# A change to a kernel

A Trainium2 kernel in raw Bass. Each change is traced through the code before it is run; then its result is given, and at the end why.

## The kernel

This version passes the check below. Parts that the changes do not touch are left out, as marked.

~~~python
from contextlib import ExitStack
import concourse.bass as bass
from concourse import mybir
F32 = mybir.dt.float32
F16 = mybir.dt.float16
BF16 = mybir.dt.bfloat16
I32 = mybir.dt.int32
I8 = mybir.dt.int8
ALU = mybir.AluOpType
ACT = mybir.ActivationFunctionType
AX_X = mybir.AxisListType.X
P = 128
# ... lines 13 to 43 left out
def vit_block(nc, x, log_dt, B, inv_A_real, A_imag, wq, wk, wv, wo, w8, wscale, bias, consts, out):
    NB, H, N, _ = x.shape
    L = out.shape[2]
    NA = L // P
    HALF = L // 2
    HEADS, HD = 32, 32
    WAVES = HEADS // 4
    HC = 8
# ... lines 52 to 54 left out
    with ExitStack() as ctx:
        def sb(name, shape, dt=F32, c=ctx):
            return c.enter_context(nc.sbuf_tensor(name, shape, dt))
        def sem(name):
            return ctx.enter_context(nc.semaphore(name))
# ... lines 60 to 68 left out
        consts_in = sem("consts_in")
        wh = sb("wh", [P, 4, NA, L], F16)
        wl = sb("wl", [P, 4, NA, L], F16)
# ... lines 72 to 84 left out
        w_in = [[sem(f"w_in{place}{j}") for j in range(NA)] for place in range(2)]
        chain_w = sem("chain_w")
        max_rdy, all_rdy, scale_rdy = sem("max_rdy"), sem("all_rdy"), sem("scale_rdy")
        wt_full, wt_high, wt_taken = sem("wt_full"), sem("wt_high"), sem("wt_taken")
# ... lines 89 to 94 left out
        TURNS = 2 * NA
# ... lines 96 to 98 left out
        def weights_turned(pe, bank, tiles, g):
# ... lines 100 to 103 left out
            for j in range(4):
                last = pe.transpose(bank[:, j], tiles[4 * hf + j][:, k * P:(k + 1) * P], ident)
            last.then_inc(wt_full, 1)
# ... lines 107 to 134 left out
        with ExitStack() as s12:
            def tb(name, shape, dt=F32, c=s12):
                return c.enter_context(nc.sbuf_tensor(name, shape, dt))
# ... lines 138 to 149 left out
            with ExitStack() as s1:
                params_in, x_in = sem("params_in"), sem("x_in")
                chain_s, dup_rdy, uw_rdy = sem("chain_s"), sem("dup_rdy"), sem("uw_rdy")
                small_act, small_rdy = sem("small_act"), sem("small_rdy")
                tr_full, tr_taken = sem("tr_full"), sem("tr_taken")
# ... lines 155 to 171 left out
                ps_t = s1.enter_context(nc.psum_tensor("ps_t", [P, 4, 4, P], F32))
# ... lines 173 to 200 left out
                def _(pool):
# ... lines 202 to 239 left out
                    for a in range(NA):
                        pool.tensor_scalar(ang1[:, 0, a], s(14), float(a), None, ALU.mult)
                        pool.tensor_scalar(ang1[:, 1, a], s(14), float(a), 0.25, ALU.mult, ALU.add)
                        last = pool.tensor_scalar(mg1[:, a], decay, float(P * a), None, ALU.mult)
# ... lines 244 to 266 left out
                    pool.tensor_tensor(s(22), s(1), s(0), ALU.add).then_inc(small_rdy, 1)
                @block.vector
                def _(dve):
# ... lines 270 to 274 left out
                    def largest(m, part=range(NA)):
                        for j in part:
                            last = tile_largest(dve, m, mx[:, m], tile(m, j), j)
# ... lines 278 to 282 left out
                    def low(m, part=range(TURNS)):
# ... lines 284 to 286 left out
                    def factors():
# ... lines 288 to 294 left out
                        for r in range(2):
                            last = dve.tensor_tensor(g1[:, r], ang1[:, 1 - r], mg1, ALU.mult)
# ... lines 297 to 320 left out
                def _(act):
# ... lines 322 to 331 left out
                    for part in range(2):
                        for row in range(2):
                            act.activation(xd[:, part, :, :, row], xn[:, :, :, part], ACT.Copy).then_inc(dup_rdy, 1)
# ... lines 335 to 346 left out
                def _(pe):
                    def row_group(g):
# ... lines 349 to 351 left out
                        for t in range(a, b):
                            last = pe.transpose(ps_t[:, g % 4, t - a], source(t), ident)
                        last.then_inc(tr_full, 1)
# ... lines 355 to 368 left out
            with ExitStack() as s2:
                turn_rdy, expo_rdy = sem("turn_rdy"), sem("expo_rdy")
                ang_rdy, rnd_rdy, sin_rdy = sem("ang_rdy"), sem("rnd_rdy"), sem("sin_rdy")
                mag_rdy, f2_rdy = sem("mag_rdy"), sem("f2_rdy")
                f1a_rdy, f1b_rdy = sem("f1a_rdy"), sem("f1b_rdy")
                k_full, k_taken = sem("k_full"), sem("k_taken")
                k_stored = [sem("k_stored0"), sem("k_stored1")]
                step_in = sem("step_in")
# ... lines 377 to 427 left out
                def _(dve):
                    def angles(q):
# ... lines 430 to 433 left out
                        dve.tensor_scalar(rnd, a, quarter, ROUND, ALU.add, ALU.add).then_inc(rnd_rdy, 1)
# ... lines 435 to 455 left out
                def _(act):
                    def magnitudes(q):
                        if q >= 2 * QUAD:
                            act.wait_ge(k_full, (q - 2 * QUAD + 1) * GP)
                        for h in range(HC):
                            last = act.activation(mag(q)[:, h], steps, ACT.Exp, scale=decay_row[:, q * HC + h:q * HC + h + 1])
                        last.then_inc(mag_rdy, 1)
# ... lines 463 to 486 left out
                def _(pe):
                    for q in range(NCH):
# ... lines 489 to 491 left out
                        for h in range(HC):
# ... lines 493 to 497 left out
                            last = pe.matmul(o, f1b[:, q % 2, h].rearrange("p c a -> p (c a)"), mag(q)[:, h], start=False, stop=True)
                            if h % 4 == 3:
                                last.then_inc(k_full, 1)
        kl = sb("kl", [P, L])
        hb = sb("hb", [P, L])
        tmp = sb("tmp", [P, L])
# ... lines 504 to 519 left out
        wsc, bia = sb("wsc", [P, L]), sb("bia", [P, L])
        negmax = sb("negmax", [P, WAVES, 4])
        rden = sb("rden", [P, 2, 4])
        coef = sb("coef", [P, 5])
        st = sb("st", [P, 2, 20])
        quant = sb("quant", [P, 3])
        pj = ctx.enter_context(nc.psum_tensor("pj", [P, 2, HALF], F32))
        sc = ctx.enter_context(nc.psum_tensor("sc", [P, 4, 4, P], F32))
        ops = ctx.enter_context(nc.psum_tensor("ops", [P, 2, 4, P], F32))
        rows_in, ready3, coef_rdy = sem("rows_in"), sem("ready3"), sem("coef_rdy")
        kl_in, h_in, stored = sem("kl_in"), sem("h_in"), sem("stored")
        dch, pch = sem("dch"), sem("pch")
        stats_rdy, root_rdy = [sem("stats1"), sem("stats2")], [sem("root1"), sem("root2")]
        sum1, sum2 = sem("sum1"), sem("sum2")
        masked, den_rdy = sem("masked"), sem("den_rdy")
        x_rdy, x_high, x_low, x_turned = sem("x_rdy"), sem("x_high"), sem("x_low"), sem("x_turned")
        q_full, q_sin, q_rot = sem("q_full"), sem("q_sin"), sem("q_rot")
        q_high, q_low, q_turned = sem("q_high"), sem("q_low"), sem("q_turned")
        k_full3, k_sin, k_rot = sem("k_full3"), sem("k_sin"), sem("k_rot")
        k_high, k_low, k_turned = sem("k_high"), sem("k_low"), sem("k_turned")
        v_full, v_high, v_low = sem("v_full"), sem("v_high"), sem("v_low")
        s_full, max_found, max_taken, p_rdy = sem("s_full"), sem("max_found"), sem("max_taken"), sem("p_rdy")
        ph_rdy, pl_rdy = sem("ph_rdy"), sem("pl_rdy")
        p_turned = [sem("p_turned0"), sem("p_turned1")]
        pv_full, o_normed = sem("pv_full"), sem("o_normed")
        o_high, o_low, o_turned = sem("o_high"), sem("o_low"), [sem("o_turned0"), sem("o_turned1")]
        op_full, op_taken = sem("op_full"), sem("op_taken")
        x2_rdy, hbias_rdy, q8_rdy, q8_turned = sem("x2_rdy"), sem("hbias_rdy"), sem("q8_rdy"), sem("q8_turned")
        f_full, f_taken, out_rdy = sem("f_full"), sem("f_taken"), sem("out_rdy")
        def need(eng, s, value):
            if value > 0:
                eng.wait_ge(s, value)
        def head(w, j):
            return 16 * (w // 4) + 4 * j + w % 4
        def hs_(t, hf):
            return t[:, hf * HALF:(hf + 1) * HALF]
        def attends(b):
# ... lines 557 to 562 stand in the diff
        w8_words = [wo_tiles[j].bitcast(I32).rearrange("p (k c) -> p k c", c=L // 4) for j in (0, 1)]
        w8_in, w8_rdy, chain_o = sem("w8_in"), sem("w8_rdy"), sem("chain_o")
        O_TURNS = range(3 * TURNS, 4 * TURNS)
        o_mx, o_top, o_all = rden[:].rearrange("p w j -> p (w j)"), negmax[:, 0, 0:1], negmax[:, 1, 0:1]
# ... lines 567 to 570 left out
        block = ctx.enter_context(nc.Block())
        @block.sync
        def _(sp):
            def load_kernel(b):
# ... lines 575 to 585 stand in the diff
                sp.dma_start_transpose(xt[:].rearrange("p r k t -> p (r k) t"),
                                       xs[:].rearrange("p r n -> p (r n)")).then_inc(x_turned, 16)
            def queries_turned(b, hf):
                sp.wait_ge(q_low, 2 * b + hf + 1)
                need(sp, s_full, 2 * b + hf - 1)
                sp.dma_start_transpose(qt[:, hf].rearrange("p r k t -> p (r k) t"),
                                       qs[:, 0].rearrange("p r n -> p (r n)")).then_inc(q_turned, 16)
            def keys_turned(b, hf):
                sp.wait_ge(k_low, 2 * b + hf + 1)
                need(sp, s_full, 2 * b + hf - 1)
                sp.dma_start_transpose(kt[:, hf].rearrange("p r k t -> p (r k) t"),
                                       qs[:, 1].rearrange("p r n -> p (r n)")).then_inc(k_turned, 16)
            def probabilities_turned(b, w):
                g = WAVES * b + w
                sp.wait_ge(pl_rdy, g + 1)
                need(sp, pv_full, g - 1)
                sp.dma_start_transpose(pt[:, g % 2].rearrange("p r j t -> p (r j) t"),
                                       psp[:, g % 2].rearrange("p r n -> p (r n)")).then_inc(p_turned[g % 2], 16)
            def outputs_turned(b, hf):
                sp.wait_ge(o_low, 2 * b + hf + 1)
                need(sp, op_full, 2 * b)
                sp.dma_start_transpose(ot[:, hf].rearrange("p r k t -> p (r k) t"),
                                       osp[:, hf].rearrange("p r n -> p (r n)")).then_inc(o_turned[hf], 16)
            def quantised_turned(b):
                sp.wait_ge(q8_rdy, b + 1)
                need(sp, f_full, 2 * b)
                sp.dma_start_transpose(q8t[:], q8).then_inc(q8_turned, 16)
# ... lines 613 to 617 left out
            for hf in range(2):
                queries_turned(0, hf)
                keys_turned(0, hf)
            sp.wait_ge(wt_full, 4 * TURNS)
            for n, words in enumerate(w8_words):
# ... lines 623 to 665 stand in the diff
                shrink, top = ((minus_xhalf, x3halves), (minus_half, three_halves))[which]
                todo = ((variance, variance, eps, ALU.add), (root, variance, minus_half, ALU.pow),
                        (half, variance, shrink, ALU.mult), (poly, root, root, ALU.mult),
                        (poly, poly, half, ALU.mult), (poly, poly, top, ALU.add))
                for step in todo:
                    pool.tensor_tensor(*step).then_inc(pch, 1)
                    roots[0] += 1
                    pool.wait_ge(pch, roots[0])
                pool.tensor_tensor(st[:, which, 19:20], root, poly, ALU.mult).then_inc(root_rdy[which], 1)
            def low(out_, full, high, high_rdy, count, done):
                pool.wait_ge(high_rdy, count)
                pool.tensor_tensor(out_, full, high, ALU.subtract).then_inc(done, 1)
            def normed_low(b):
                low(xs[:, 1], kl[:], xs[:, 0], x_high, b + 1, x_low)
            def queries_low(b, hf):
                low(qs[:, 0, 1], qr[:, 0], qs[:, 0, 0], q_high, 2 * b + hf + 1, q_low)
            def keys_low(b, hf):
                low(qs[:, 1, 1], qr[:, 1], qs[:, 1, 0], k_high, 2 * b + hf + 1, k_low)
            def outputs_low(b, hf):
                low(osp[:, hf, 1], hs_(o[:].rearrange("p h d -> p (h d)"), hf), osp[:, hf, 0], o_high, 2 * b + hf + 1, o_low)
            def probabilities_low(b, w):
                g = WAVES * b + w
                low(psp[:, g % 2, 1], pr[:, g % 2].rearrange("p j t -> p (j t)"), psp[:, g % 2, 0], ph_rdy, g + 1, pl_rdy)
            def weights8(n):
                pool.wait_ge(w8_in, 32)
                pool.tensor_copy(wf[:, 4 * n:4 * n + 4].rearrange("p k n -> p (k n)"),
                                 w8_words[n].rearrange("p k c -> p (k c)").bitcast(I8)).then_inc(w8_rdy, 1)
            inverse_root(0, 0)
            normed_low(0)
            over_partitions(pool, 3, o_all, o_top)
# ... lines 696 to 731 stand in the diff
                last = dve.bn_stats(st[:, which, 6 * hf:6 * hf + 6], hs_(src, hf))
                if hf:
                    last.then_inc((sum1, sum2)[which], 1)
                    dve.wait_ge((sum1, sum2)[which], b + 1)
                    dve.bn_aggr(st[:, which, 12:14], st[:, which, 0:12]).then_inc(stats_rdy[which], 1)
            def normed(b, which, dst, src):
                dve.wait_ge(root_rdy[which], b + 1)
                return dve.tensor_scalar(dst, src, st[:, which, 12:13], st[:, which, 19:20], ALU.subtract, ALU.mult)
            def kernel_statistics(b):
                dve.wait_ge(kl_in, 16 * (b + 1))
                for hf in range(2):
                    half_statistics(b, 0, kl, hf)
            def kernel_normed(b):
                normed(b, 0, kl[:], kl[:]).then_inc(x_rdy, 1)
            def residual(b, hf):
# ... lines 747 to 758 stand in the diff
            def row_largest(b):
                dve.wait_ge(x2_rdy, b + 1)
                linked(dve.tensor_reduce(quant[:, 0:1], tmp[:], AX_X, ALU.max, apply_absolute_value=True), 5 * b + 1)
            def quantise(b):
                linked(dve.tensor_scalar(quant[:, 1:2], quant[:, 0:1], 1.0 / 127.0, None, ALU.mult), 5 * b + 2)
                linked(dve.tensor_scalar(quant[:, 2:3], quant[:, 1:2], 1e-12, None, ALU.max), 5 * b + 3)
                linked(dve.reciprocal(quant[:, 2:3], quant[:, 2:3]), 5 * b + 4)
                linked(dve.tensor_scalar(tmp[:], tmp[:], quant[:, 2:3], ROUND, ALU.mult, ALU.add), 5 * b + 5)
                dve.wait_ge(o_turned[1], 16 * (b + 1))
                dve.tensor_scalar(q8, tmp[:], ROUND, None, ALU.subtract).then_inc(q8_rdy, 1)
            def values_low(b, hf):
                dve.wait_ge(v_high, 2 * b + hf + 1)
                hh = slice(16 * hf, 16 * hf + 16)
                dve.scalar_tensor_tensor(out=vl[:, hh], in0=pj[:, 1 - hf].rearrange("p (j d) -> p j d", d=HD), scalar=V_SHIFT / X_SCALE,
                                         in1=vh[:, hh, 0:HD], op0=ALU.mult, op1=ALU.subtract).then_inc(v_low, 1)
            def rotate(bank, c, dst, done):
                s3, t3, d3 = (a.rearrange("p (m r) -> p m r", r=2) for a in (pj[:, bank], sinp[:], dst))
                dve.scalar_tensor_tensor(out=d3[:, :, 0], in0=s3[:, :, 0], scalar=c, in1=t3[:, :, 1],
                                         op0=ALU.mult, op1=ALU.subtract)
                dve.scalar_tensor_tensor(out=d3[:, :, 1], in0=s3[:, :, 1], scalar=c, in1=t3[:, :, 0],
                                         op0=ALU.mult, op1=ALU.add).then_inc(done, 1)
            def queries_rotated(b, hf):
                dve.wait_ge(q_sin, 2 * b + hf + 1)
                need(dve, q_low, 2 * b + hf)
                rotate(1 - hf, coef[:, 0:1], qr[:, 0], q_rot)
            def keys_rotated(b, hf):
                dve.wait_ge(k_sin, 2 * b + hf + 1)
                need(dve, k_low, 2 * b + hf)
                rotate(hf, coef[:, 2:3], qr[:, 1], k_rot)
            def maxima(b, w):
                g = WAVES * b + w
                dve.wait_ge(s_full, 2 * b + w // 4 + 1)
                s4 = sc[:, w % 4]
                dve.tensor_tensor(s4, s4, mask.unsqueeze(1).to_broadcast([P, 4, P]), ALU.add).then_inc(masked, 1)
                dve.wait_ge(masked, g + 1)
                dve.tensor_reduce(negmax[:, w], s4, AX_X, ALU.max, negate=True).then_inc(max_found, 1)
                dve.wait_ge(max_found, g + 1)
                dve.tensor_scalar(negmax[:, w], negmax[:, w], P_BIAS, None, ALU.add).then_inc(max_taken, 1)
            def normalise(b, w):
                g = WAVES * b + w
                dve.wait_ge(pv_full, g + 1)
                need(dve, o_low, 2 * (b - 1) + w // 4 + 1)
                res = ops[:, g % 2].rearrange("p k t -> p (k t)")[:, 0:4 * (HD + 1)].rearrange("p (j d) -> p j d", d=HD + 1)
                dve.reciprocal(rden[:, g % 2], res[:, :, HD]).then_inc(den_rdy, 1)
                dve.wait_ge(den_rdy, g + 1)
                dve.tensor_tensor(o[:, head(w, 0):head(w, 3) + 1:4], res[:, :, 0:HD],
                                  rden[:, g % 2].unsqueeze(2).to_broadcast([P, 4, HD]), ALU.mult).then_inc(o_normed, 1)
            def ffn_out(b, hf):
                dve.wait_ge(f_full, 2 * b + hf + 1)
                dve.scalar_tensor_tensor(out=hs_(tmp, hf), in0=pj[:, hf], scalar=quant[:, 1:2], in1=hs_(wsc, hf),
                                         op0=ALU.mult, op1=ALU.mult).then_inc(f_taken, 1)
# ... lines 810 to 816 stand in the diff
                for r, t in enumerate((cosine, sine)):
                    dve.tensor_scalar(coef[:, 2 * m + r:2 * m + r + 1], t, unscale[:, m:m + 1], sc_,
                                      ALU.mult, ALU.mult).then_inc(coef_rdy, 1)
# ... lines 820 to 830 left out
            queries_rotated(0, 0)
            for j in range(NA // 2, NA):
                last = tile_largest(dve, 3, o_mx, wo_tiles[j], j)
            chain(last)
            tiles_largest(dve, 3, o_top, o_mx)
            keys_rotated(0, 0)
            power(dve, chain, 3, o_all)
            dve.tensor_scalar(coef[:, 4:5], unscale[:, 2:3], unscale[:, 3:4], 1.0 / V_SHIFT,
                              ALU.mult, ALU.mult).then_inc(coef_rdy, 1)
            dve.wait_ge(coef_rdy, 6)
            for n, unit in enumerate(((values_low, 0), (queries_rotated, 1), (keys_rotated, 1), (values_low, 1))):
# ... lines 842 to 893 stand in the diff
                act.wait_ge(x_rdy, b + 1)
                need(act, x_turned, 16 * b)
                act.activation(xs[:, 0], kl[:], ACT.Copy).then_inc(x_high, 1)
            def queries_sine(b, hf):
                n = 2 * b + hf
                act.wait_ge(q_full, n + 1)
                need(act, k_rot, n)
                act.activation(sinp[:], pj[:, 1 - hf], ACT.Copy, scale=coef[:, 1:2]).then_inc(q_sin, 1)
            def keys_sine(b, hf):
# ... lines 903 to 905 left out
                act.activation(sinp[:], pj[:, hf], ACT.Copy, scale=coef[:, 3:4]).then_inc(k_sin, 1)
            def queries_high(b, hf):
                n = 2 * b + hf
                act.wait_ge(q_rot, n + 1)
                need(act, q_turned, 16 * n)
                act.activation(qs[:, 0, 0], qr[:, 0], ACT.Copy).then_inc(q_high, 1)
            def keys_high(b, hf):
                n = 2 * b + hf
                act.wait_ge(k_rot, n + 1)
                need(act, k_turned, 16 * n)
                act.activation(qs[:, 1, 0], qr[:, 1], ACT.Copy).then_inc(k_high, 1)
            def values_high(b, hf):
                act.wait_ge(v_full, 2 * b + hf + 1)
                need(act, pv_full, WAVES * (b - 1) + 4 * hf + 4)
                act.activation(vh[:, 16 * hf:16 * hf + 16, 0:HD], pj[:, 1 - hf].rearrange("p (j d) -> p j d", d=HD), ACT.Copy,
                               scale=V_SHIFT / X_SCALE).then_inc(v_high, 1)
            def probabilities(b, w):
                g = WAVES * b + w
                act.wait_ge(max_taken, g + 1)
                need(act, pl_rdy, g - 1)
                for j in range(4):
                    last = act.activation(pr[:, g % 2, j], sc[:, w % 4, j], ACT.Exp, bias=negmax[:, w, j:j + 1])
                last.then_inc(p_rdy, 1)
                act.wait_ge(p_rdy, g + 1)
                need(act, p_turned[g % 2], 16 * (g // 2))
                act.activation(psp[:, g % 2, 0], pr[:, g % 2].rearrange("p j t -> p (j t)"), ACT.Copy).then_inc(ph_rdy, 1)
            def outputs_high(b, hf):
                act.wait_ge(o_normed, WAVES * b + 4 * hf + 4)
                need(act, (o_turned[0], q8_turned)[hf], 16 * b)
                act.activation(osp[:, hf, 0], hs_(o[:].rearrange("p h d -> p (h d)"), hf), ACT.Copy).then_inc(o_high, 1)
# ... lines 936 to 938 left out
            queries_high(0, 0)
            keys_sine(0, 0)
            keys_high(0, 0)
# ... lines 942 to 946 left out
            queries_high(0, 1)
# ... lines 948 to 950 left out
            keys_high(0, 1)
            for g in turns_after(4):
                weights_high(act, o_bank(g), g)
# ... lines 954 to 960 stand in the diff
                    if w == 1 and rest_in_loop(i):
                        queries_sine(i, 1)
                    if w == 2 and rest_in_loop(i):
# ... lines 964 to 998 stand in the diff
                return xt[:, 1, k]
            def o_high_of(k):
                return ot[:, k // 4, 0, k % 4]
            def o_low_of(k):
                return ot[:, k // 4, 1, k % 4]
            def queries(b, hf):
                pe.wait_ge(x_turned, 16 * (b + 1))
                products(0, hf, 1 - hf, x_high_of, x_low_of, q_full)
            def keys(b, hf):
                products(1, hf, hf, x_high_of, x_low_of, k_full3)
            def values(b, hf):
                products(2, hf, 1 - hf, x_high_of, x_low_of, v_full)
            def projected(b, hf):
                for half_turned in o_turned:
                    pe.wait_ge(half_turned, 16 * (b + 1))
                products(3, hf, 1 - hf, o_high_of, o_low_of, op_full)
            def scores(b, hf):
                pe.wait_ge(q_turned, 16 * (2 * b + hf + 1))
                pe.wait_ge(k_turned, 16 * (2 * b + hf + 1))
                need(pe, p_rdy, WAVES * b + 4 * hf)
                for c in range(4):
                    for n, (qp, kp) in enumerate(((0, 0), (0, 1), (1, 0))):
                        for r in range(4):
                            g = slice(HD * r, HD * r + HD)
                            last = pe.matmul(sc[:, r, c], qt[g, hf, qp, c], kt[g, hf, kp, c], start=n == 0, stop=n == 2)
                last.then_inc(s_full, 1)
            def weigh(b, w):
                g = WAVES * b + w
                pe.wait_ge(p_turned[g % 2], 16 * (g // 2 + 1))
                pe.wait_ge(v_low, 2 * b + w // 4 + 1)
                need(pe, o_normed, g - 1)
                for j in range(4):
                    at, h = j * (HD + 1), head(w, j)
                    pe.matmul(oview[:, g % 2, at:at + HD + 1], pt[:, g % 2, 0, j], vh[:, h], start=True, stop=False)
                    pe.matmul(oview[:, g % 2, at:at + HD], pt[:, g % 2, 0, j], vl[:, h], start=False, stop=False)
                    last = pe.matmul(oview[:, g % 2, at:at + HD + 1], pt[:, g % 2, 1, j], vh[:, h], start=False, stop=True)
                last.then_inc(pv_full, 1)
            def ffn(b, hf):
                pe.wait_ge(q8_turned, 16 * (b + 1))
                for k in range(NA):
                    last = pe.matmul(pj[:, hf], q8t[:, k], wf[:, k, hf * HALF:(hf + 1) * HALF], start=k == 0, stop=k == NA - 1)
                last.then_inc(f_full, 1)
# ... lines 1041 to 1050 left out
            pe.wait_ge(k_rot, 1)
            queries(0, 1)
            o_weights_turned(3)
            pe.wait_ge(v_low, 1)
            keys(0, 1)
            o_weights_turned(4)
            pe.wait_ge(q_rot, 2)
# ... lines 1058 to 1088 stand in the diff
                            else:
                                pe.wait_ge(k_rot, 2 * i + 1)
                            queries(i, 1)
                    if w == 1 and rest_in_loop(i):
                        if i >= 2:
                            pe.wait_ge(f_taken, 2 * (i - 2) + 2)
                        else:
                            pe.wait_ge(v_low, 2 * i + 1)
                        keys(i, 1)
# ... lines 1098 to 1128 stand in the diff
    import numpy as _np
    import concourse.bacc as _bacc
    from concourse import mybir as _mybir
    from concourse.bass_utils import run_bass_kernel_spmd as _run
# ... lines 1133 to 1142 left out
    cst[:, C_MASK:C_MASK + 128] = _np.triu(_np.full((128, 128), MASKED), 1)
# ... lines 1144 to 1159 left out
~~~

## The check

Each version is built for the chip and then run in the instruction-level simulator with its race detector on. The run must end, and the outputs must be finite and agree with the reference within bounds. A version can fail by a data race, a semaphore race, a deadlock, NaN or inf, wrong values, a read of memory that it has not written, or a refusal by the build. The simulator fills memory that was never written with NaN and refuses most reads of bytes that still belong to an earlier tile.

## Change 1, to the kernel above

~~~diff
--- before.py
+++ after.py
@@ -557,6 +557,20 @@
             return 0 <= b < NB
         def rest_in_loop(b):
             return 1 <= b < NB
+        LAST = NB - 1
+        LAST_SOFTMAX = ((0,), (1,), (2, 3), (4,), (5, 6), (7,), (), ())
+        LAST_WEIGH = ((), (), (0,), (1, 2), (3,), (4, 5, 6, 7), (), ())
+        def softmax_in(i, w):
+            if not attends(i):
+                return ()
+            return tuple((i, v) for v in (LAST_SOFTMAX[w] if i == LAST else (w,)))
+        def weighed_in(i, w):
+            before = ((i - 1, 6 + w),) if w < 2 and 0 < i < NB else ()
+            if i == LAST:
+                return before + tuple((i, v) for v in LAST_WEIGH[w])
+            return before + (((i, w - 2),) if w >= 2 and attends(i) else ())
+        def stream(b):
+            return kl if b == LAST else hb
         k_rows = k_dram.rearrange("(c a) h s -> c h a s", a=NA)
         wo_tiles = [hb[:], tmp[:], pr[:].rearrange("p b j t -> p (b j t)"), pt[:].rearrange("p b r j t -> p (b r j t)").bitcast(F32),
                     o[:].rearrange("p h d -> p (h d)"), osp[:].rearrange("p h r n -> p (h r n)").bitcast(F32), wsc[:], bia[:]]
@@ -575,11 +589,14 @@
                 need(sp, x_low, b)
                 sp.dma_start(kl[:].rearrange("p (a s) -> p a s", s=P), k_rows[b]).then_inc(kl_in, 16)
             def load_residual(b):
-                need(sp, stored, 16 * b)
-                sp.dma_start(hb[:].rearrange("p (a s) -> p a s", s=P), k_rows[b]).then_inc(h_in, 16)
+                if b == LAST:
+                    sp.wait_ge(x_low, NB)
+                else:
+                    need(sp, stored, 16 * b)
+                sp.dma_start(stream(b)[:].rearrange("p (a s) -> p a s", s=P), k_rows[b]).then_inc(h_in, 16)
             def store(b):
                 sp.wait_ge(out_rdy, b + 1)
-                sp.dma_start(out[b], hb[:]).then_inc(stored, 16)
+                sp.dma_start(out[b], stream(b)[:]).then_inc(stored, 16)
             def normed_turned(b):
                 sp.wait_ge(x_low, b + 1)
                 need(sp, v_full, 2 * b)
@@ -623,43 +640,49 @@
                 sp.dma_start(words, w8.rearrange("(k p) n -> p k n", p=P)[:, 4 * n:4 * n + 4]).then_inc(w8_in, 16)
             sp.dma_start(wsc[:], wscale.rearrange("(o n) -> o n", o=1).to_broadcast([P, L])).then_inc(rows_in, 16)
             sp.dma_start(bia[:], bias.rearrange("(o n) -> o n", o=1).to_broadcast([P, L])).then_inc(rows_in, 16)
-            for i in range(NB + 2):
+            for i in range(NB):
                 for w in range(WAVES):
-                    if w == 6 and attends(i - 1):
+                    if w == 6 and i:
                         quantised_turned(i - 1)
-                    if attends(i):
-                        probabilities_turned(i, w)
+                    if w == 7 and i < LAST:
+                        keys_turned(i + 1, 0)
+                    for softmax in softmax_in(i, w):
+                        probabilities_turned(*softmax)
                     if w == 1:
-                        if attends(i - 2):
+                        if i >= 2:
                             store(i - 2)
+                        if i:
+                            outputs_turned(i - 1, 1)
                         if rest_in_loop(i):
                             queries_turned(i, 1)
-                        if attends(i - 1):
-                            outputs_turned(i - 1, 1)
                     if w == 2:
                         if rest_in_loop(i):
                             keys_turned(i, 1)
                         if i == 1:
                             sp.wait_ge(w8_rdy, 1)
-                        if attends(i - 1):
+                        if i:
                             load_residual(i - 1)
-                    if w == 3 and attends(i + 1):
+                    if w == 3 and i < LAST:
                         normed_turned(i + 1)
-                    if w == 4 and attends(i + 2):
+                    if w == 3 and i == LAST:
+                        load_residual(LAST)
+                    if w == 4 and i + 2 < NB:
                         load_kernel(i + 2)
-                    if w == 5 and attends(i):
+                    if w == 5:
                         outputs_turned(i, 0)
-                    if w == 6 and attends(i + 1):
+                    if w == 6 and i < LAST:
                         queries_turned(i + 1, 0)
-                    if w == 7 and attends(i + 1):
-                        keys_turned(i + 1, 0)
+            outputs_turned(LAST, 1)
+            store(LAST - 1)
+            quantised_turned(LAST)
+            store(LAST)
             sp.wait_ge(stored, 16 * NB)
         @block.gpsimd
         def _(pool):
             roots = [0]
             def add_bias(b):
                 pool.wait_ge(x2_rdy, b + 1)
-                pool.tensor_tensor(hb[:], hb[:], bia[:], ALU.add).then_inc(hbias_rdy, 1)
+                pool.tensor_tensor(stream(b)[:], stream(b)[:], bia[:], ALU.add).then_inc(hbias_rdy, 1)
             def inverse_root(b, which):
                 pool.wait_ge(stats_rdy[which], b + 1)
                 variance, root, half, poly = (st[:, which, c:c + 1] for c in (13, 16, 17, 18))
@@ -696,36 +719,39 @@
             for hf in range(2):
                 queries_low(0, hf)
                 keys_low(0, hf)
-            for i in range(NB + 2):
+            for i in range(NB):
                 for w in range(WAVES):
-                    if w == 5 and attends(i - 1):
+                    if w == 5 and i:
                         inverse_root(i - 1, 1)
-                    if attends(i):
-                        probabilities_low(i, w)
+                    if w == 1 and i:
+                        outputs_low(i - 1, 1)
+                    if w == 7 and i < LAST:
+                        keys_low(i + 1, 0)
+                    for softmax in softmax_in(i, w):
+                        probabilities_low(*softmax)
                     if w == 1:
-                        if attends(i - 1):
-                            outputs_low(i - 1, 1)
                         if rest_in_loop(i):
                             queries_low(i, 1)
-                        if attends(i + 1):
+                        if i < LAST:
                             inverse_root(i + 1, 0)
                     if w == 2 and rest_in_loop(i):
                         keys_low(i, 1)
-                    if w == 3 and attends(i + 1):
+                    if w == 3 and i < LAST:
                         normed_low(i + 1)
                     if i == 0 and w in (4, 6):
                         weights8(w // 2 - 2)
-                    if w == 5 and attends(i):
+                    if w == 5:
                         outputs_low(i, 0)
                     if w == 6:
-                        if attends(i - 1):
+                        if i:
                             if i == 1:
                                 pool.wait_ge(rows_in, 32)
                             add_bias(i - 1)
-                        if attends(i + 1):
+                        if i < LAST:
                             queries_low(i + 1, 0)
-                    if w == 7 and attends(i + 1):
-                        keys_low(i + 1, 0)
+            outputs_low(LAST, 1)
+            inverse_root(LAST, 1)
+            add_bias(LAST)
         @block.vector
         def _(dve):
             def half_statistics(b, which, src, hf):
@@ -747,12 +773,12 @@
                 if hf == 0:
                     dve.wait_ge(h_in, 16 * (b + 1))
                 dve.wait_ge(op_full, 2 * b + hf + 1)
-                dve.scalar_tensor_tensor(out=hs_(hb, hf), in0=pj[:, 1 - hf], scalar=coef[:, 4:5], in1=hs_(hb, hf),
+                dve.scalar_tensor_tensor(out=hs_(stream(b), hf), in0=pj[:, 1 - hf], scalar=coef[:, 4:5], in1=hs_(stream(b), hf),
                                          op0=ALU.mult, op1=ALU.add).then_inc(op_taken, 1)
                 dve.wait_ge(op_taken, 2 * b + hf + 1)
-                half_statistics(b, 1, hb, hf)
+                half_statistics(b, 1, stream(b), hf)
             def residual_normed(b):
-                normed(b, 1, tmp[:], hb[:]).then_inc(x2_rdy, 1)
+                normed(b, 1, tmp[:], stream(b)[:]).then_inc(x2_rdy, 1)
             def linked(ins, count):
                 ins.then_inc(dch, 1)
                 dve.wait_ge(dch, count)
@@ -810,7 +836,7 @@
                 dve.wait_ge(f_taken, 2 * b + hf + 1)
                 if hf == 0:
                     dve.wait_ge(hbias_rdy, b + 1)
-                last = dve.tensor_tensor(hs_(hb, hf), hs_(hb, hf), hs_(tmp, hf), ALU.add)
+                last = dve.tensor_tensor(hs_(stream(b), hf), hs_(stream(b), hf), hs_(tmp, hf), ALU.add)
                 if hf == 1:
                     last.then_inc(out_rdy, 1)
             for m, sc_ in ((0, HD ** -0.5 / X_SCALE), (1, 1.0 / X_SCALE)):
@@ -842,52 +868,61 @@
                 unit[0](0, unit[1])
                 for g in turns_after(n + 2):
                     weights_low(dve, o_bank(g), g)
-            for i in range(NB + 2):
+            for i in range(NB):
                 for w in range(WAVES):
                     if w == 0:
                         if rest_in_loop(i):
                             values_low(i, 0)
-                        if attends(i - 2):
+                        if i >= 2:
                             ffn_out(i - 2, 0)
-                    if w == 5 and attends(i - 1):
+                            ffn_out(i - 2, 1)
+                    if w == 5 and i:
                         residual(i - 1, 1)
-                    if w == 6 and attends(i - 1):
+                    if w == 6 and i:
                         if i == 1:
                             dve.wait_ge(rows_in, 32)
                         row_largest(i - 1)
-                    if attends(i):
-                        maxima(i, w)
-                    if w == 6 and attends(i - 1):
+                    if w == 6 and i < LAST:
+                        queries_rotated(i + 1, 0)
+                    if w == 7:
+                        for weighed in weighed_in(i, w):
+                            normalise(*weighed)
+                        if i < LAST:
+                            keys_rotated(i + 1, 0)
+                    for softmax in softmax_in(i, w):
+                        maxima(*softmax)
+                    if w == 6 and i:
                         quantise(i - 1)
-                    if w < 2:
-                        if attends(i - 1):
-                            normalise(i - 1, 6 + w)
-                    elif attends(i):
-                        normalise(i, w - 2)
-                    if w == 0 and attends(i - 2):
-                        ffn_out(i - 2, 1)
+                    if w < 7:
+                        for weighed in weighed_in(i, w):
+                            normalise(*weighed)
                     if w == 1:
                         if rest_in_loop(i):
                             queries_rotated(i, 1)
-                        if attends(i + 1):
+                        if i < LAST:
                             kernel_statistics(i + 1)
                     if w == 2:
                         if rest_in_loop(i):
                             keys_rotated(i, 1)
-                        if attends(i + 1):
+                        if i < LAST:
                             kernel_normed(i + 1)
                     if w == 3 and rest_in_loop(i):
                         values_low(i, 1)
-                    if w == 4 and attends(i - 1):
+                    if w == 4 and i:
                         residual(i - 1, 0)
-                    if w == 5 and attends(i - 1):
+                    if w == 5 and i:
                         if i == 1:
                             dve.wait_ge(w8_rdy, 2)
                         residual_normed(i - 1)
-                    if w == 6 and attends(i + 1):
-                        queries_rotated(i + 1, 0)
-                    if w == 7 and attends(i + 1):
-                        keys_rotated(i + 1, 0)
+            residual(LAST, 0)
+            residual(LAST, 1)
+            ffn_out(LAST - 1, 0)
+            ffn_out(LAST - 1, 1)
+            residual_normed(LAST)
+            row_largest(LAST)
+            quantise(LAST)
+            ffn_out(LAST, 0)
+            ffn_out(LAST, 1)
         @block.scalar
         def _(act):
             def normed_high(b):
@@ -954,7 +989,7 @@
             values_high(0, 1)
             for g in turns_after(5):
                 weights_high(act, o_bank(g), g)
-            for i in range(NB + 2):
+            for i in range(NB):
                 for w in range(WAVES):
                     if w == 0 and rest_in_loop(i):
                         values_high(i, 0)
@@ -964,35 +999,35 @@
                         keys_sine(i, 1)
                     if w == 3 and rest_in_loop(i):
                         values_high(i, 1)
-                    if w == 6 and attends(i + 1):
+                    if w == 6 and i < LAST:
                         queries_sine(i + 1, 0)
-                    if w == 7 and attends(i + 1):
+                    if w == 7 and i < LAST:
                         keys_sine(i + 1, 0)
-                    if attends(i):
-                        probabilities(i, w)
-                    if w == 1:
-                        if attends(i - 1):
-                            outputs_high(i - 1, 1)
-                        if rest_in_loop(i):
-                            queries_high(i, 1)
+                        keys_high(i + 1, 0)
+                    if w == 1 and i:
+                        outputs_high(i - 1, 1)
+                    for softmax in softmax_in(i, w):
+                        probabilities(*softmax)
+                    if w == 1 and rest_in_loop(i):
+                        queries_high(i, 1)
                     if w == 2 and rest_in_loop(i):
                         keys_high(i, 1)
-                    if w == 3 and attends(i + 1):
+                    if w == 3 and i < LAST:
                         normed_high(i + 1)
-                    if w == 5 and attends(i):
+                    if w == 5:
                         outputs_high(i, 0)
-                    if w == 6 and attends(i + 1):
+                    if w == 6 and i < LAST:
                         queries_high(i + 1, 0)
-                    if w == 7 and attends(i + 1):
-                        keys_high(i + 1, 0)
+            outputs_high(LAST, 1)
         @block.tensor
         def _(pe):
-            def products(m, hf, bank, high, low, full):
+            def products(m, hf, bank, high, low, full, ks=range(NA)):
                 hx = slice(hf * HALF, (hf + 1) * HALF)
-                todo = [(k, a, w) for k in range(NA) for a, w in ((high, wh), (high, wl), (low, wh))]
-                for n, (k, a, w) in enumerate(todo):
-                    last = pe.matmul(pj[:, bank], a(k), w[:, m, k, hx], start=n == 0, stop=n == len(todo) - 1)
-                last.then_inc(full, 1)
+                for k in ks:
+                    for n, (a, w) in enumerate(((high, wh), (high, wl), (low, wh))):
+                        last = pe.matmul(pj[:, bank], a(k), w[:, m, k, hx], start=(k, n) == (0, 0), stop=(k, n) == (NA - 1, 2))
+                if NA - 1 in ks:
+                    last.then_inc(full, 1)
             def x_high_of(k):
                 return xt[:, 0, k]
             def x_low_of(k):
@@ -1058,31 +1093,23 @@
             values(0, 1)
             o_weights_turned(5)
             pe.wait_ge(wt_taken, 4 * TURNS)
-            for i in range(NB + 2):
+            for i in range(NB):
                 for w in range(WAVES):
+                    if w == 0 and i >= 2:
+                        if i == 2:
+                            pe.wait_ge(w8_rdy, 2)
+                        pe.wait_ge(k_rot, 2 * i + 1)
+                        ffn(i - 2, 0)
+                        pe.wait_ge(v_low, 2 * i + 1)
+                        ffn(i - 2, 1)
+                    if w == 3 and i == LAST:
+                        scores(i, 1)
+                    if w == 4 and i < LAST:
+                        scores(i, 1)
+                    for weighed in weighed_in(i, w):
+                        weigh(*weighed)
                     if w == 0:
-                        if attends(i - 2):
-                            if i == 2:
-                                pe.wait_ge(w8_rdy, 2)
-                            if i < NB:
-                                pe.wait_ge(k_rot, 2 * i + 1)
-                            else:
-                                pe.wait_ge(op_taken, 2 * (i - 2) + 2)
-                            ffn(i - 2, 0)
-                        if attends(i):
-                            scores(i, 0)
-                    if w == 4 and attends(i):
-                        scores(i, 1)
-                    if w < 2:
-                        if attends(i - 1):
-                            weigh(i - 1, 6 + w)
-                    elif attends(i):
-                        weigh(i, w - 2)
-                    if w == 0:
-                        if attends(i - 2):
-                            if i < NB:
-                                pe.wait_ge(v_low, 2 * i + 1)
-                            ffn(i - 2, 1)
+                        scores(i, 0)
                         if rest_in_loop(i):
                             if i >= 2:
                                 pe.wait_ge(f_taken, 2 * (i - 2) + 1)
@@ -1098,31 +1125,39 @@
                     if w == 2 and rest_in_loop(i):
                         pe.wait_ge(q_rot, 2 * i + 2)
                         values(i, 1)
-                    if w == 3 and attends(i - 1):
-                        if i < NB:
-                            pe.wait_ge(k_rot, 2 * i + 2)
-                        else:
-                            pe.wait_ge(f_taken, 2 * (i - 2) + 2)
+                    if w == 3 and i:
+                        pe.wait_ge(k_rot, 2 * i + 2)
                         projected(i - 1, 0)
-                    if w == 4 and attends(i - 1):
-                        if i < NB:
-                            pe.wait_ge(v_low, 2 * i + 2)
+                    if w == 4 and i:
+                        pe.wait_ge(v_low, 2 * i + 2)
                         projected(i - 1, 1)
-                    if w == 5 and attends(i + 1):
+                    if w == 5 and i < LAST:
                         if i:
                             pe.wait_ge(op_taken, 2 * (i - 1) + 1)
                         else:
                             pe.wait_ge(k_rot, 2)
                         queries(i + 1, 0)
-                    if w == 6 and attends(i + 1):
+                    if w == 6 and i < LAST:
                         if i:
                             pe.wait_ge(op_taken, 2 * (i - 1) + 2)
                         else:
                             pe.wait_ge(v_low, 2)
                         keys(i + 1, 0)
-                    if w == 7 and attends(i + 1):
+                    if w == 7 and i < LAST:
                         pe.wait_ge(q_rot, 2 * (i + 1) + 1)
                         values(i + 1, 0)
+            for part in range(2):
+                pe.wait_ge(o_turned[part], 16 * NB)
+                for hf in range(2):
+                    pe.wait_ge(op_taken, 2 * (LAST - 1) + hf + 1)
+                    products(3, hf, 1 - hf, o_high_of, o_low_of, op_full, range(4 * part, 4 * part + 4))
+            for b in (LAST - 1, LAST):
+                for hf in range(2):
+                    if b < LAST:
+                        pe.wait_ge(op_taken, 2 * LAST + 2 - hf)
+                    else:
+                        pe.wait_ge(f_taken, 2 * (LAST - 1) + hf + 1)
+                    ffn(b, hf)
 _INS = ["x", "L0_tok_log_dt", "L0_tok_B", "L0_tok_inv_A_real", "L0_tok_A_imag", "L0_attn_wq", "L0_attn_wk",
         "L0_attn_wv", "L0_attn_wo", "L0_ffn_qweight_t", "L0_ffn_wscale", "L0_ffn_bias"]
 def kernel(**inputs):
~~~

### Trace

1. Hunks in order.
- Helpers: `LAST`, `LAST_SOFTMAX`, `LAST_WEIGH`, `softmax_in`, `weighed_in`, and `stream` (kl for the last batch, hb otherwise).
- SP: `load_residual` and `store` use `stream`. The loop becomes `range(NB)`, `keys_turned(i + 1, 0)` moves ahead of the wave-7 softmax, `outputs_turned(i - 1, 1)` moves ahead of `queries_turned(i, 1)`, and a tail is added. Touches kl, hb, kt, pt, ot, h_in, stored.
- Pool: `add_bias` on `stream`; `outputs_low` and `keys_low` move earlier; a tail is added.
- DVE: residual, statistics and `ffn_out` on `stream`; both `ffn_out` halves at w == 0; rotations move earlier; a tail is added.
- ACT: `keys_high` and `outputs_high` move earlier; a tail is added.
- PE: `products` takes `ks`; both ffn halves come first at w == 0; `scores(LAST, 1)` moves to w == 3; weighing follows `weighed_in`; a tail is added with pj banks 0 and 1.

2. Sizes. WAVES = HEADS // 4 = 8. NB comes from x.shape and is not printed as a number. The tail calls `store(LAST - 1)` and the loops use `i >= 2`, so NB is at least 2. Write b for LAST. The global wave number is g = 8b + w.

3. Helper tables for i = b. Softmax: w0 (0), w1 (1), w2 (2, 3), w3 (4), w4 (5, 6), w5 (7). Weigh: w0 (b-1, 6), w1 (b-1, 7), w2 (0), w3 (1, 2), w4 (3), w5 (4..7). Each wave appears once and in ascending order, so counts on pl_rdy, p_rdy and pv_full keep their meaning.

4. A middle trip, 1 <= i < LAST, at w == 7. Can `keys_turned(i + 1, 0)` before `probabilities_turned(i, 7)` stall? It waits for `k_low` 2(i+1)+1, from Pool's `keys_low(i + 1, 0)`, now also ahead of `probabilities_low(i, 7)`. That waits for ACT `keys_high`, which comes before `probabilities(i, 7)` and waits for `k_rot`. DVE does `normalise(i, 5)` and then `keys_rotated`. `normalise(i, 5)` needs `weigh(i, 5)`, which PE issues at the head of w7 on probabilities turned at w5. `k_full3` comes from PE `keys(i + 1, 0)` at w6. The chain runs. kt[:, 0] is guarded by `need(sp, s_full, 2 * b + hf - 1)`, here 2i+1, which is `scores(i, 0)` finished.

5. The same trip at w == 6. DVE puts `queries_rotated(i + 1, 0)` ahead of `maxima(i, 6)`. `q_sin` comes from ACT at w6 before its softmax, and `q_full` from PE `queries(i + 1, 0)` at w5, whose `op_taken` 2(i-1)+1 was given by `residual(i - 1, 0)` at DVE w4. No cycle.

6. At w == 0 with i >= 2, PE runs `ffn(i - 2, 0)` into bank 0 after `k_rot` 2i+1 and `ffn(i - 2, 1)` into bank 1 after `v_low` 2i+1. DVE gives the latter with `values_low(i, 0)` before `ffn_out`. Bank 1 is therefore read before it is rewritten. `hbias_rdy` i-1 comes from Pool at trip i-1, w6. This is closed by `dve.wait_ge(hbias_rdy, b + 1)` meeting an increment already issued.

7. w == 1: ACT `outputs_high(i - 1, 1)` waits for `o_normed` 8i, from DVE `normalise(i - 1, 7)` at w1 after `maxima(i, 1)`. That needs only `s_full` and `pv_full` 8i, and `weigh(i - 1, 7)` needs probabilities turned in the previous trip. It runs.

8. Now the last trip, w == 2, on SP. The loop body runs `for softmax in softmax_in(i, w): probabilities_turned(*softmax)` first, so waves 2 and 3, and only afterwards `if rest_in_loop(i): keys_turned(i, 1)`. `rest_in_loop(b)` is true since 1 <= b < NB. What does wave 3 wait for? `need(sp, pv_full, g - 1)` with g = 8b + 3 is `pv_full >= 8b + 2`.

9. Who brings `pv_full` to 8b + 2? `weigh(b-1, 7)` makes it 8b and `weigh(b, 0)` at PE w2 makes it 8b + 1. `weigh(b, 1)` makes it 8b + 2, and `LAST_WEIGH[3] = (1, 2)` places that at w == 3. No other instruction shown increments `pv_full`.

10. What stands before `weigh(b, 1)` in the PE stream? `if w == 3 and i == LAST: scores(i, 1)`, ahead of `for weighed in weighed_in(i, w)`. `scores(b, 1)` begins with `pe.wait_ge(q_turned, 16 * (2b + 2))`, met by SP at w1, and then `pe.wait_ge(k_turned, 16 * (2b + 2))`.

11. Who brings `k_turned` to 16(2b + 2)? Each `keys_turned` adds 16. The prologue gives two, each earlier trip gives `(i + 1, 0)` at w7, and trips i >= 1 give `(i, 1)` at w2. Entering trip b, the count is 16(2b + 1) (for b = 1: (0,0), (0,1), (1,0) = 48 against a need of 64). The missing 16 come only from `keys_turned(b, 1)`, behind the SP wait of step 8.

12. The circle: SP waits for `pv_full` 8b + 2, which needs `weigh(b, 1)`. PE is stopped in front of it on `k_turned`, which needs `keys_turned(b, 1)`, later in SP's own stream. A wait in an engine's stream holds what follows, so neither side moves. Did the old order escape it? Old SP at w2 turned only wave 2, needing 8b + 1 from `weigh(b, 0)`, then did the keys. The circle is new, and independent of timing.

13. Remaining places. The load of the last residual into kl waits `sp.wait_ge(x_low, NB)`. Pool's `low` waited for `x_high`, so both readers of kl are finished. `products` with parts (0..3) and (4..7) keeps one start at (0, 0) and one stop; the two halves' groups sit in separate pj banks. The weighing at w5 lies past the stop and is never reached. In PSUM, `scores(b, 1)` needs `p_rdy` 8b + 4, which ACT can reach without pt (`need(act, p_turned[...])` for wave 3 asks for wave 1's turn only), so that wait is not the culprit.

14. Weighing: no race was found in trips before LAST, and the run arrives at trip LAST on every schedule. There SP and PE wait on each other at waves 2 and 3. The forecast is a hang, before any output of the last batches is stored.

Verdict before the run: it deadlocks (chance of passing: 3 in 100).

### Result

The version deadlocked.

~~~text
DeadlockException: Deadlock detected!
simulate(): machine quiescent with 20 timeline(s) still parked — deadlock:
  core 0 I-14965: parked on SemWait { wait: SyncWait { sync_type: semaphore, id: 178, ant_name: Some("k_turned"), wait_mode: sem_ge_imm, wait_value: Some(512), wait_reg: None }, receive_overhead_ns: 12 }
  core 0 I-2743: parked on SemWait { wait: SyncWait { sync_type: semaphore, id: 190, ant_name: Some("pv_full"), wait_mode: sem_ge_imm, wait_value: Some(122), wait_reg: None }, receive_overhead_ns: 0 }
  core 0 I-3706: parked on SemWait { wait: SyncWait { sync_type: semaphore, id: 186, ant_name: Some("ph_rdy"), wait_mode: sem_ge_imm, wait_value: Some(125), wait_reg: None }, receive_overhead_ns: 35 }
[cut]
~~~

## Why change 1 failed

Another version passed the same check. Against the failing version:

~~~diff
--- before.py
+++ after.py
@@ -527,7 +527,7 @@
         sc = ctx.enter_context(nc.psum_tensor("sc", [P, 4, 4, P], F32))
         ops = ctx.enter_context(nc.psum_tensor("ops", [P, 2, 4, P], F32))
         rows_in, ready3, coef_rdy = sem("rows_in"), sem("ready3"), sem("coef_rdy")
-        kl_in, h_in, stored = sem("kl_in"), sem("h_in"), sem("stored")
+        kl_in, h_in, last_in, stored = sem("kl_in"), sem("h_in"), sem("last_in"), sem("stored")
         dch, pch = sem("dch"), sem("pch")
         stats_rdy, root_rdy = [sem("stats1"), sem("stats2")], [sem("root1"), sem("root2")]
         sum1, sum2 = sem("sum1"), sem("sum2")
@@ -593,7 +593,7 @@
                     sp.wait_ge(x_low, NB)
                 else:
                     need(sp, stored, 16 * b)
-                sp.dma_start(stream(b)[:].rearrange("p (a s) -> p a s", s=P), k_rows[b]).then_inc(h_in, 16)
+                sp.dma_start(stream(b)[:].rearrange("p (a s) -> p a s", s=P), k_rows[b]).then_inc(last_in if b == LAST else h_in, 16)
             def store(b):
                 sp.wait_ge(out_rdy, b + 1)
                 sp.dma_start(out[b], stream(b)[:]).then_inc(stored, 16)
@@ -646,6 +646,8 @@
                         quantised_turned(i - 1)
                     if w == 7 and i < LAST:
                         keys_turned(i + 1, 0)
+                    if w == 2 and rest_in_loop(i):
+                        keys_turned(i, 1)
                     for softmax in softmax_in(i, w):
                         probabilities_turned(*softmax)
                     if w == 1:
@@ -656,8 +658,6 @@
                         if rest_in_loop(i):
                             queries_turned(i, 1)
                     if w == 2:
-                        if rest_in_loop(i):
-                            keys_turned(i, 1)
                         if i == 1:
                             sp.wait_ge(w8_rdy, 1)
                         if i:
@@ -771,7 +771,10 @@
                 normed(b, 0, kl[:], kl[:]).then_inc(x_rdy, 1)
             def residual(b, hf):
                 if hf == 0:
-                    dve.wait_ge(h_in, 16 * (b + 1))
+                    if b == LAST:
+                        dve.wait_ge(last_in, 16)
+                    else:
+                        dve.wait_ge(h_in, 16 * (b + 1))
                 dve.wait_ge(op_full, 2 * b + hf + 1)
                 dve.scalar_tensor_tensor(out=hs_(stream(b), hf), in0=pj[:, 1 - hf], scalar=coef[:, 4:5], in1=hs_(stream(b), hf),
                                          op0=ALU.mult, op1=ALU.add).then_inc(op_taken, 1)
@@ -918,6 +921,7 @@
             residual(LAST, 1)
             ffn_out(LAST - 1, 0)
             ffn_out(LAST - 1, 1)
+            dve.wait_ge(out_rdy, LAST)
             residual_normed(LAST)
             row_largest(LAST)
             quantise(LAST)
~~~

SP and PE wait on each other in the last trip. `wait_value: Some(512)` on `k_turned` is `16 * (2 * b + hf + 1)` with b = 15, hf = 1, so LAST = 15 and NB = 16. PE is parked there in `scores(i, 1)`, which the change put at `w == 3 and i == LAST`, ahead of the weighing. Before that trip `k_turned` stands at 16 * 31 = 496. The missing 16 come from `keys_turned(15, 1)`.

SP issues that only after `for softmax in softmax_in(i, w)`, which at w = 2 now holds waves 2 and 3. Wave 3 has g = 123 and waits for `pv_full` >= 122, the second parked line. That needs `weigh(15, 1)`, which stands behind PE's wait. Pool's `ph_rdy` 125 is a consequence: wave 4 needs the scores that were never made.

The earlier kernel turned only wave 2 before the keys, needing 121, and did its second scores at w = 4 in every trip. The repair puts `if w == 2 and rest_in_loop(i): keys_turned(i, 1)` ahead of the softmax loop and removes the later call. That cuts the circle, a cure and not a silencing. The passing version also differs in two other places: the last residual load gets its own semaphore `last_in`, and DVE waits for `out_rdy` before `residual_normed(LAST)`. Neither touches the wait on `k_turned` or the one on `pv_full`, so neither could cut the circle.

The rule comes from the code and the message: each stream stops at its own wait. A chip would hang too; the Trainium skill's page on debugging hangs names unsatisfiable semaphore waits as a usual cause.

The trace in hindsight. The forecast was right. Steps 8 to 12 decided it, and their formulas give 122 and 512 at b = 15, as printed.

Step 7 is false in "That needs only `s_full` and `pv_full` 8i": `normalise(i - 1, 7)` also has `need(dve, o_low, ...)`, here 2i - 2, supplied by `outputs_low(i - 2, 1)` in the trip before, so its finding stands.

Step 13 checked the readers of kl but not that `load_residual(LAST - 1)` and `load_residual(LAST)` can be in flight together on `h_in`, where the second's increments may fill the first's count. It also did not look at the DVE tail, where `residual_normed(LAST)` writes tmp straight after `ffn_out(LAST - 1, 1)` reads it. The passing version guards both places. Neither doubt was tested by the failing run, since the hang came first. The result settles NB = 16 and the circle. No deciding line was left out.

To carry over. When a change moves several waves into one step of one engine's stream and pulls a consumer forward on another, list for each moved item the count it waits for, and check that its supplier does not stand behind a wait fed by something later in the first stream. Do this for the specially scheduled last trip with its own numbers.
